# A change to a kernel

A Trainium2 kernel in raw Bass. Each change is traced through the code before it is run; then its result is given, and at the end why.

## The inputs

The reference program's inputs, by name, type and shape:

~~~text
x: float32 [16, 128, 256]
ctx_2048: float32 [16, 128, 256]
L0_attn_W_dq: float32 [256, 64]
L0_attn_W_uq: float32 [64, 256]
L0_attn_q_ln_g: float32 [64]
L0_attn_q_ln_b: float32 [64]
L0_attn_W_dkv: float32 [256, 64]
L0_attn_W_ukv: float32 [64, 512]
L0_attn_kv_ln_g: float32 [64]
L0_attn_kv_ln_b: float32 [64]
L0_attn_W_o: float32 [256, 256]
L0_xattn_ssm_kernel: float32 [16, 256]
L0_xattn_D: float32 [16]
L0_ffn_gate_w: float32 [16, 256]
L0_ffn_w13: float32 [16, 352, 256]
L0_ffn_w2: float32 [16, 256, 176]
L0_ffn_sw13: float32 [704, 256]
L0_ffn_sw2: float32 [256, 352]
~~~

## The kernel

This version passes the check below. Parts that the changes do not touch are left out, as marked.

~~~python
from contextlib import ExitStack
import concourse.bass as bass
from concourse import mybir
F32 = mybir.dt.float32
F32R = mybir.dt.float32r
BF16 = mybir.dt.bfloat16
ALU = mybir.AluOpType
ACT = mybir.ActivationFunctionType
AX_X = mybir.AxisListType.X
P = 128
B, S, D = 16, 128, 256
DC = D // P
LAT = 64
H, DH = 16, 16
HS, HD = 16, 8
E, I = 16, 176
TOP = 6
NS = 2
NE = E + NS
UC = 2 * I
NW_UP = DC * NE * UC
HCOLS = NE * I
NCH = -(-HCOLS // P)
LAST = HCOLS - (NCH - 1) * P
NW_DN = NCH * D
SL_UP, SL_DN = NW_UP // B, NW_DN // B
NG = -(-NCH // 4)
EPS = 1e-5
MASKED = -1e30
SCRATCH = 7608
PAIRS = HD * HD
TURN_AT = {0: 5, 1: 8, 2: 11, 3: 14, 4: 16}
DOWN_AT = {0: 7, 1: 10, 2: 13, 3: 16}
TAIL_TURN_AT = {5: 1, 6: 3}
TAIL_DOWN_AT = {4: 0, 5: 3, 6: 5}
CONV_AT = {0: 1, 1: 2, 2: 4, 3: 6}
MIX_AT = {0: 3, 1: 4, 2: 6, 3: 7}
class Tile:
    def __init__(self, n, p, half):
        self.n, self.p, self.half = n, p, half
def fixed(n):
    return Tile(n, n % 2, n // 2)
def looped(k, off):
    return Tile(k * 2 + off, off % 2, k + off // 2)
def later(t):
    return Tile(t.n + 1, 1 - t.p, t.half + t.p)
def wait(eng, sem, value):
    if not isinstance(value, int) or value > 0:
        eng.wait_ge(sem, value)
class Chain:
    def __init__(self, eng, sem, base):
        self.eng, self.sem, self.base, self.k = eng, sem, base, 0
    def link(self, ins):
        ins.then_inc(self.sem, 1)
        self.k += 1
        self.eng.wait_ge(self.sem, self.base + self.k)
    def close(self, links):
        assert self.k == links, (self.k, links)
def build(nc, x, ctx_t, lat_down, lat_gb, lat_up, w_o, toep, gate_w, w_up, w_dn, out):
    x2_dram = nc.dram_tensor("x2_scratch", (B * S, D), F32).ap()
    x2_heads = x2_dram.rearrange("(b h i) d -> h b i d", b=B, h=HS)
    out_heads = out.rearrange("b (h i) d -> h b i d", h=HS)
    with ExitStack() as ctx:
        def sb(name, shape, dt=F32):
            return ctx.enter_context(nc.sbuf_tensor(name, shape, dt))
        def bank(name):
            return ctx.enter_context(nc.psum_tensor(name, [P, 512], F32))
        def sem(name):
            return ctx.enter_context(nc.semaphore(name))
        wu_hi = sb("wu_hi", [P, NW_UP], F32R)
        wu_lo = sb("wu_lo", [P, NW_UP], F32R)
        wd_hi = sb("wd_hi", [P, NW_DN], F32R)
        wd_lo = sb("wd_lo", [P, NW_DN], F32R)
        gw_hi = sb("gw_hi", [P, DC * E], F32R)
        gw_lo = sb("gw_lo", [P, DC * E], F32R)
        ident = sb("ident", [P, P])
        ident_b = sb("ident_b", [P, P], BF16)
        causal = sb("causal", [P, 4 * P], BF16)
        half_neg = sb("half_neg", [P, 2])
        eps = sb("eps", [P, 2])
        gb = sb("gb", [P, 2])
        with nc.sbuf_tensor("keys_blocks", [P, 4 * 4 * P], F32) as keys_blocks:
            kT = keys_blocks[:, :]
        kv_hi = sb("kv_hi", [P, DC, B * PAIRS], F32R)
        hT_hi = sb("hT_hi", [P, 4, P], F32R)
        hT_lo = sb("hT_lo", [P, 4, P], F32R)
        kv_lo = sb("kv_lo", [P, DC, B * PAIRS], F32R)
        t_hi = sb("t_hi", [P, 2 * P], F32R)
        t_lo = sb("t_lo", [P, 2 * P], F32R)
        xT_hi = sb("xT_hi", [P, 2, DC, P], F32R)
        xT_lo = sb("xT_lo", [P, 2, DC, P], F32R)
        st = sb("st", [P, 2, 6])
        mv = sb("mv", [P, 2])
        ve = sb("ve", [P, 2])
        rstd = sb("rstd", [P, 2])
        mv2 = sb("mv2", [P, 2, 2])
        rstd2 = sb("rstd2", [P, 2])
        nmax = sb("nmax", [P, H])
        rden = sb("rden", [P, H])
        held = sb("held", [P, 1])
        g_max = sb("g_max", [P, 1])
        g_sum = sb("g_sum", [P, 2])
        g_exp = sb("g_exp", [P, E])
        g_score = sb("g_score", [P, E + 8 - TOP])
        g_rest = sb("g_rest", [P, E + 8 - TOP])
        g_top = sb("g_top", [P, 8])
        g_sel = sb("g_sel", [P, E])
        comb = sb("comb", [P, 2, NE])
        scratch = sb("scratch", [P, SCRATCH])
        at = {"a": 0, "b": 0}
        def carve(stage, cols):
            first = at[stage]
            at[stage] += cols
            assert at[stage] <= SCRATCH
            return scratch[:, first:first + cols]
        stage_up = carve("a", SL_UP)
        stage_dn = carve("a", SL_DN)
        x_in = carve("a", D)
        xn = carve("a", D)
        xnT = carve("a", D)
        w_lat = carve("a", DC * 2 * LAT)
        lat_n = carve("a", 2 * LAT)
        latT = carve("a", P)
        qT = carve("a", DC * P)
        probs = carve("a", 2 * 4 * P)
        probsT = carve("a", 2 * 4 * P)
        x_res = carve("a", D)
        vals = carve("a", H * (DH + 1)).rearrange("p (h c) -> p h c", h=H)
        att = carve("a", D)
        attT = carve("a", D)
        gw = attT[:, 0:DC * E]
        w_latup = carve("a", 4 * D)
        w_out = carve("a", DC * D)
        toep_in = carve("b", 2 * P + 1)
        ctx_in = carve("b", D)
        kv = carve("b", B * PAIRS)
# ... lines 137 to 153 left out
        conv_b = banks[5:7]
        misc_b = banks[7]
        consts_loaded = sem("consts_loaded")
        consts_made = sem("consts_made")
# ... lines 158 to 175 left out
        q_taken = sem("q_taken")
        kT_zeroed = sem("kT_zeroed")
        k_taken = sem("k_taken")
        v_taken = sem("v_taken")
# ... lines 180 to 188 left out
        attT_ready = sem("attT_ready")
        proj_done = sem("proj_done")
        x2_made = sem("x2_made")
        x2_stored = sem("x2_stored")
        attn_vec = sem("attn_vec")
        attn_pool = sem("attn_pool")
        x2_loaded = sem("x2_loaded")
        ctx_loaded = sem("ctx_loaded")
        toep_loaded = sem("toep_loaded")
        q_stats = sem("q_stats")
        q_rstd = sem("q_rstd")
        q_normed = sem("q_normed")
        q_turned = sem("q_turned")
        qT_ready = sem("qT_ready")
        kv_made = sem("kv_made")
        kv_hi_ready = sem("kv_hi_ready")
        kv_lo_ready = sem("kv_lo_ready")
        toep_made = sem("toep_made")
        toep_hi_ready = sem("toep_hi_ready")
        toep_lo_ready = sem("toep_lo_ready")
        conv_done = sem("conv_done")
        conv_taken = sem("conv_taken")
        conv_mixed = sem("conv_mixed")
        conv_turned = sem("conv_turned")
        x3_made = sem("x3_made")
        x3_stats = sem("x3_stats")
        x3_rstd = sem("x3_rstd")
        x3_normed = sem("x3_normed")
        x3_turned = sem("x3_turned")
        xT_hi_ready = sem("xT_hi_ready")
        xT_lo_ready = sem("xT_lo_ready")
        gate_done = sem("gate_done")
        gate_max = sem("gate_max")
        gate_exp = sem("gate_exp")
        up_done = sem("up_done")
        silu_done = sem("silu_done")
        h_made = sem("h_made")
        h_turned = sem("h_turned")
        hT_hi_ready = sem("hT_hi_ready")
        hT_lo_ready = sem("hT_lo_ready")
        down_read = sem("down_read")
        out_made = sem("out_made")
        out_stored = sem("out_stored")
        front_vec = sem("front_vec")
        front_pool = sem("front_pool")
        ATTN_CONSTS = 6
        FRONT_LINKS = 13
        def hold(value):
            if not isinstance(value, int):
                nc.vector.memset(held[:, :], 0.0)
        block = ctx.enter_context(nc.Block())
        def all_tiles(eng, tile):
            tile(fixed(0), None, fixed(1), fixed(2))
            with eng.Fori(0, (HS - 4) // 2) as k:
                for o in (1, 2):
                    tile(looped(k, o), looped(k, o - 1), looped(k, o + 1), looped(k, o + 2))
            tile(fixed(HS - 3), fixed(HS - 4), fixed(HS - 2), fixed(HS - 1))
            tile(fixed(HS - 2), fixed(HS - 3), fixed(HS - 1), None)
            tile(fixed(HS - 1), fixed(HS - 2), None, None)
        @block.sync
        def _(sp):
            def load_x(b):
                wait(sp, x_normed, b)
                sp.dma_start(x_in, x[b]).then_inc(x_loaded, 16)
            def load_stage(b):
                wait(sp, weights_split, b * 4)
                sp.dma_start(stage_up, w_up[:, bass.ds(b * SL_UP, SL_UP)]).then_inc(stage_loaded, 16)
                sp.dma_start(stage_dn, w_dn[:, bass.ds(b * SL_DN, SL_DN)]).then_inc(stage_loaded, 16)
            def load_res(b):
                wait(sp, x2_stored, b * 16)
                sp.dma_start(x_res, x[b]).then_inc(xres_loaded, 16)
            def store_x2(b):
                sp.wait_ge(x2_made, b + 1)
                sp.dma_start(x2_dram[bass.ds(b * S, S), :], x_res).then_inc(x2_stored, 16)
# ... lines 263 to 270 left out
            def batch(b):
                load_x(b + 2)
                store_x2(b - 1)
                load_res(b)
                load_stage(b + 2)
# ... lines 276 to 283 left out
            def load_x2(t):
                wait(sp, x3_made, t.n)
                sp.dma_start(x2_in, x2_heads[t.n]).then_inc(x2_loaded, 16)
            def load_toep(t):
                wait(sp, toep_lo_ready, t.n)
                sp.dma_start(toep_in, toep[t.n]).then_inc(toep_loaded, 16)
            def load_ctx(t):
                wait(sp, kv_made, t.n * 2)
                sp.dma_start(ctx_in, ctx_t[t.n]).then_inc(ctx_loaded, 16)
            def store_out(t):
                sp.wait_ge(out_made, t.n + 1)
                sp.dma_start(out_heads[t.n], x3[t.p]).then_inc(out_stored, 16)
# ... lines 296 to 298 left out
            store_x2(B - 2)
            load_res(B - 1)
            load_ctx(fixed(1))
            load_toep(fixed(1))
            store_x2(B - 1)
            sp.wait_ge(x2_stored, 16 * B)
            load_x2(fixed(0))
            load_x2(fixed(1))
            load_ctx(fixed(2))
            def tile(t, prev, nxt, after):
                if after:
                    load_toep(after)
                if prev:
                    store_out(prev)
                if after:
                    load_x2(after)
                    if not (isinstance(after.n, int) and after.n == HS - 1):
                        load_ctx(later(after))
            all_tiles(sp, tile)
            store_out(fixed(HS - 1))
            sp.wait_ge(out_stored, 16 * HS)
        @block.gpsimd
        def _(pool):
            g = nc.gpsimd
            g.memset(half_neg[:, :], -0.5).then_inc(attn_pool, 1)
            g.memset(eps[:, :], EPS).then_inc(attn_pool, 1)
            g.memset(ident[:, :], 0.0).then_inc(attn_pool, 1)
            g.memset(ident_b[:, :], 0.0).then_inc(attn_pool, 1)
            g.memset(causal[:, :], 0.0).then_inc(attn_pool, 1)
            g.memset(comb[:, :, E:NE], 1.0).then_inc(attn_pool, 1)
            g.memset(g_score[:, E:], -1.0).then_inc(attn_pool, 1)
            g.memset(vals[:, :, DH:DH + 1], 1.0).then_inc(attn_pool, 1)
            g.memset(kT, 0.0).then_inc(kT_zeroed, 1)
            pool.wait_ge(attn_pool, 8)
            g.affine_select(out=ident[:, :], in_=ident[:, :], compare_op=ALU.not_equal, fill=1.0, base=0,
                            pattern=[[-1, P]], channel_multiplier=1).then_inc(consts_made, 1)
            g.affine_select(out=ident_b[:, :], in_=ident_b[:, :], compare_op=ALU.not_equal, fill=1.0, base=0,
                            pattern=[[-1, P]], channel_multiplier=1).then_inc(consts_made, 1)
            g.affine_select(out=causal[:, :].rearrange("p (h k) -> p h k", h=4),
                            in_=causal[:, :].rearrange("p (h k) -> p h k", h=4), compare_op=ALU.is_ge,
                            fill=MASKED, base=0, pattern=[[0, 4], [-1, P]],
                            channel_multiplier=1).then_inc(consts_made, 1)
            pool.wait_ge(consts_loaded, 16 * 5)
            g.tensor_copy(gw_hi[:, :], gw).then_inc(gw_split, 1)
            pool.wait_ge(gw_split, 1)
            g.tensor_tensor(gw_lo[:, :], gw, gw_hi[:, :].bitcast(F32), ALU.subtract).then_inc(gw_split, 1)
            def rstd_x(b):
                pool.wait_ge(x_stats, b + 1)
                g.tensor_tensor(ve[:, 0:1], mv[:, 1:2], eps[:, 0:1], ALU.add).then_inc(attn_pool, 1)
                pool.wait_ge(attn_pool, b * 2 + 9)
                g.tensor_tensor(rstd[:, 0:1], ve[:, 0:1], half_neg[:, 0:1], ALU.pow).then_inc(x_rstd, 1)
            def rstd_lat(b):
                pool.wait_ge(x_rstd, b + 1)
                pool.wait_ge(lat_stats, b + 1)
                g.tensor_tensor(ve[:, :], mv2[:, :, 1], eps[:, :], ALU.add).then_inc(attn_pool, 1)
                pool.wait_ge(attn_pool, b * 2 + 10)
                g.tensor_tensor(rstd2[:, :], ve[:, :], half_neg[:, :], ALU.pow).then_inc(lat_rstd, 1)
            def split_up(b):
                pool.wait_ge(stage_loaded, b * 32 + 32)
                up = bass.ds(b * SL_UP, SL_UP)
                g.tensor_copy(wu_hi[:, up], stage_up).then_inc(weights_split, 1)
                pool.wait_ge(weights_split, b * 4 + 1)
                g.tensor_tensor(wu_lo[:, up], stage_up, wu_hi[:, up].bitcast(F32),
                                ALU.subtract).then_inc(weights_split, 1)
            def split_dn(b):
                dn = bass.ds(b * SL_DN, SL_DN)
                g.tensor_copy(wd_hi[:, dn], stage_dn).then_inc(weights_split, 1)
                pool.wait_ge(weights_split, b * 4 + 3)
                g.tensor_tensor(wd_lo[:, dn], stage_dn, wd_hi[:, dn].bitcast(F32),
                                ALU.subtract).then_inc(weights_split, 1)
            rstd_x(0)
            rstd_lat(0)
            rstd_x(1)
            split_up(0)
            split_dn(0)
            with pool.Fori(0, B - 2) as b:
                rstd_lat(b + 1)
                rstd_x(b + 2)
                split_up(b + 1)
                split_dn(b + 1)
            rstd_lat(B - 1)
            split_up(B - 1)
            split_dn(B - 1)
            def rstd_of(t, stats, done):
                pool.wait_ge(stats, t.n + 1)
                g.tensor_tensor(ve[:, 0:1], mv[:, 1:2], eps[:, 0:1], ALU.add).then_inc(front_pool, 1)
                pool.wait_ge(front_pool, t.n * 2 + (1 if done is q_rstd else 2))
                g.tensor_tensor(rstd[:, 0:1], ve[:, 0:1], half_neg[:, 0:1], ALU.pow).then_inc(done, 1)
            def make_kv(t, lc):
                if lc == 0:
                    pool.wait_ge(ctx_loaded, t.n * 16 + 16)
                c = ctx_in[:, lc * P:(lc + 1) * P].rearrange("p (b i) -> p b i", b=B)
                shape = [P, B, HD, HD]
                wait(pool, kv_lo_ready, t.n * 2 + lc)
                g.tensor_tensor(kv.rearrange("p (b j i) -> p b j i", b=B, j=HD), c.unsqueeze(3).broadcast_to(shape),
                                c.unsqueeze(2).broadcast_to(shape), ALU.mult).then_inc(kv_made, 1)
            def kv_rest(t, lc):
                pool.wait_ge(kv_hi_ready, t.n * 2 + lc + 1)
                g.tensor_tensor(kv_lo[:, lc, :], kv, kv_hi[:, lc, :].bitcast(F32),
                                ALU.subtract).then_inc(kv_lo_ready, 1)
            def tile(t, prev, nxt, after):
                if after:
                    make_kv(after, 0)
                    kv_rest(after, 0)
                if nxt:
                    rstd_of(nxt, x3_stats, x3_rstd)
                if after:
                    make_kv(after, 1)
                    rstd_of(after, q_stats, q_rstd)
                    kv_rest(after, 1)
            make_kv(fixed(1), 0)
            rstd_of(fixed(0), q_stats, q_rstd)
            kv_rest(fixed(1), 0)
            rstd_of(fixed(0), x3_stats, x3_rstd)
            make_kv(fixed(1), 1)
            rstd_of(fixed(1), q_stats, q_rstd)
            kv_rest(fixed(1), 1)
            all_tiles(pool, tile)
        @block.scalar
        def _(act):
            a = nc.scalar
            def take_xnT(b):
                act.wait_ge(xn_turned, b + 1)
                wait(act, lat_done, b)
                a.copy(xnT, front_b[:, 0:D]).then_inc(xnT_ready, 1)
            def take_latT(b):
                act.wait_ge(lat_turned, b + 1)
                a.activation(latT, front_b[:, 3 * P:4 * P], ACT.Identity, bias=gb[:, 1:2],
                             scale=gb[:, 0:1]).then_inc(latT_ready, 1)
            def take_k(b):
                act.wait_ge(k_done, b + 1)
                wait(act, scores_done, b * 4)
                for r in range(4):
                    rows = slice(32 * r, 32 * r + 32)
                    a.copy(kT[rows, 4 * P * r:4 * P * (r + 1)], front_b[rows, :]).then_inc(k_taken, 1)
            def exps(b, r):
                act.wait_ge(row_max, b * 4 + r + 1)
                wait(act, p_turned, b * 4 + r - 1)
                for s in range(4 * r, 4 * r + 4):
                    ins = a.activation(probs[:, (s % 8) * P:(s % 8 + 1) * P], score_b[r][:, (s % 4) * P:(s % 4 + 1) * P],
                                       ACT.Exp, bias=nmax[:, s:s + 1])
                ins.then_inc(exp_done, 1)
            def take_attT(b):
                act.wait_ge(att_turned, b + 1)
                a.copy(attT, proj_b[:, 0:D]).then_inc(attT_ready, 1)
            def batch(b, n1, n2):
                exps(b, 2)
                if isinstance(b, int) and b == 0:
                    act.wait_ge(gw_split, 2)
                else:
                    take_attT(b - 1)
                exps(b, 3)
                if n1 is not None:
                    take_latT(n1)
                    take_k(n1)
                act.wait_ge(p_turned, b * 4 + 4)
                act.wait_ge(weighed, b * 4 + 2)
                a.copy(probsT[:, 4 * P:8 * P], score_b[3][:, :]).then_inc(pT_taken_s, 1)
                if n1 is not None:
                    exps(n1, 0)
                    exps(n1, 1)
                if n2 is not None:
                    take_xnT(n2)
            act.wait_ge(consts_loaded, 16 * 5)
            take_xnT(0)
            take_latT(0)
            act.wait_ge(kT_zeroed, 1)
            take_k(0)
            exps(0, 0)
            exps(0, 1)
            take_xnT(1)
            batch(0, 1, 2)
            with act.Fori(1, B - 2) as b:
                batch(b, b + 1, b + 2)
            batch(B - 2, B - 1, None)
            batch(B - 1, None, None)
            def kv_round(t, lc):
                act.wait_ge(kv_made, t.n * 2 + lc + 1)
                wait(act, conv_done, t.n * 4)
                src = kv_first if isinstance(t.n, int) and t.n == 0 and lc == 1 else kv
                a.copy(kv_hi[:, lc, :], src).then_inc(kv_hi_ready, 1)
            def take_qT(t):
                act.wait_ge(q_turned, t.n + 1)
                wait(act, conv_mixed, t.n * 4)
                a.copy(xqT, misc_b[:, 0:D]).then_inc(qT_ready, 1)
            def toep_round(t):
                act.wait_ge(toep_made, t.n + 1)
                wait(act, conv_done, t.n * 4)
                a.copy(t_hi[:, :], toep_in[:, 0:2 * P]).then_inc(toep_hi_ready, 1)
            def x3T_round(t):
                act.wait_ge(x3_turned, t.n + 1)
                a.copy(xT_hi[:, t.p, :, :], misc_b[:, 0:D].rearrange("p (c n) -> p c n", c=DC)).then_inc(xT_hi_ready, 1)
            def gate_exponent(t):
                act.wait_ge(gate_max, t.n + 1)
                a.activation(g_exp[:, :], misc_b[:, D:D + E], ACT.Exp, bias=g_max[:, 0:1]).then_inc(gate_exp, 1)
            def silu(t, e):
                act.wait_ge(up_done, t.n * NE + e + 1)
                a.activation(sil[:, (e % 3) * I:(e % 3 + 1) * I], up_b[e % 3][:, 0:I], ACT.Silu).then_inc(silu_done, 1)
            def h_round(t, grp):
                act.wait_ge(h_turned, t.n * NG + grp + 1)
                wait(act, down_read, t.n * NG + grp)
                n = min(4, NCH - 4 * grp)
                rows = P if grp < NG - 1 else LAST
                a.copy(hT_hi[0:rows, 0:n, :],
                       turn_b[0:rows, 0:n * P].rearrange("p (c n) -> p c n", c=n)).then_inc(hT_hi_ready, 1)
            def tile(t, prev, nxt, after):
                for e in range(NE):
                    silu(t, e)
                    for grp, s in TAIL_TURN_AT.items():
                        if prev and s == e:
                            h_round(prev, grp)
                    for grp, s in TURN_AT.items():
                        if s == e:
                            h_round(t, grp)
                    if nxt and e == 1:
                        take_qT(nxt)
                    if after and e == 7:
                        kv_round(after, 0)
                    if after and e == 10:
                        toep_round(after)
                    if nxt and e == 12:
                        x3T_round(nxt)
                    if after and e == 13:
                        kv_round(after, 1)
                    if nxt and e == 14:
                        gate_exponent(nxt)
            toep_round(fixed(0))
            kv_round(fixed(0), 0)
            kv_round(fixed(0), 1)
            take_attT(B - 1)
            take_qT(fixed(0))
            kv_round(fixed(1), 0)
            toep_round(fixed(1))
            x3T_round(fixed(0))
            gate_exponent(fixed(0))
            kv_round(fixed(1), 1)
            all_tiles(act, tile)
            h_round(fixed(HS - 1), 5)
            h_round(fixed(HS - 1), 6)
        @block.vector
        def _(dve):
            v = nc.vector
            def x_statistics(b):
                dve.wait_ge(x_loaded, b * 16 + 16)
                v.bn_stats(st[:, 0, :], x_in).then_inc(attn_vec, 1)
                dve.wait_ge(attn_vec, {0: 1, 1: 3}[b] if isinstance(b, int) and b < 2 else b * 3 - 1)
                hold(b)
                v.bn_aggr(mv[:, :], st[:, 0, :]).then_inc(x_stats, 1)
            def norm_x(b):
                dve.wait_ge(x_rstd, b + 1)
                wait(dve, xn_turned, b)
                v.tensor_scalar(xn, x_in, mv[:, 0:1], rstd[:, 0:1], ALU.subtract, ALU.mult).then_inc(x_normed, 1)
            def lat_statistics(b):
                dve.wait_ge(lat_done, b + 1)
                for i in range(2):
                    ins = v.bn_stats(st[:, i, :], front_b[:, 2 * P + i * LAT:2 * P + (i + 1) * LAT])
                ins.then_inc(attn_vec, 1)
                dve.wait_ge(attn_vec, 2 if isinstance(b, int) and b == 0 else b * 3 + 1)
                hold(b)
                for i in range(2):
                    ins = v.bn_aggr(mv2[:, i, :], st[:, i, :])
                ins.then_inc(lat_stats, 1)
            def norm_lat(b):
                dve.wait_ge(lat_rstd, b + 1)
                wait(dve, lat_turned, b)
                for i in range(2):
                    ins = v.tensor_scalar(lat_n[:, i * LAT:(i + 1) * LAT],
                                          front_b[:, 2 * P + i * LAT:2 * P + (i + 1) * LAT],
                                          mv2[:, i, 0:1], rstd2[:, i:i + 1], ALU.subtract, ALU.mult)
                ins.then_inc(lat_normed, 1)
            def take_q(b):
                dve.wait_ge(q_done, b + 1)
                wait(dve, scores_done, b * 4)
                v.tensor_scalar(qT, qv_b[:, 0:D], float(DH) ** -0.5, None, ALU.mult).then_inc(q_taken, 1)
            def take_v(b):
                wait(dve, weighed, b * 4)
                v.tensor_copy(vals[:, :, 0:DH],
                              qv_b[:, D:2 * D].rearrange("p (h c) -> p h c", h=H)).then_inc(v_taken, 1)
            def take_pT(b, r):
                dve.wait_ge(p_turned, b * 4 + r + 1)
                wait(dve, weighed, b * 4 + r - 1)
                v.tensor_copy(probsT[:, (r % 2) * 4 * P:(r % 2 + 1) * 4 * P], score_b[r][:, :]).then_inc(pT_taken_v, 1)
            def row_maxima(b):
                for r in range(4):
                    dve.wait_ge(scores_done, b * 4 + r + 1)
                    wait(dve, exp_done, b * 4 + r - 3)
                    v.tensor_reduce(nmax[:, 4 * r:4 * r + 4], score_b[r][:, :].rearrange("p (h k) -> p h k", h=4),
                                    AX_X, ALU.max, negate=True).then_inc(row_max, 1)
            def take_proj(b):
                dve.wait_ge(proj_done, b + 1)
                dve.wait_ge(xres_loaded, b * 16 + 16)
                v.tensor_tensor(x_res, proj_b[:, D:2 * D], x_res, ALU.add).then_inc(x2_made, 1)
            def norm_att(b, links):
                dve.wait_ge(weighed, b * 4 + 4)
                o = pv_b[:, 0:H * (DH + 1)].rearrange("p (h c) -> p h c", h=H)
                v.reciprocal(rden[:, :], o[:, :, DH]).then_inc(attn_vec, 1)
                dve.wait_ge(attn_vec, links)
                wait(dve, att_turned, b)
                v.tensor_tensor(att.rearrange("p (h c) -> p h c", h=H), o[:, :, 0:DH],
                                rden[:, :].unsqueeze(2).broadcast_to([P, H, DH]), ALU.mult).then_inc(att_normed, 1)
            def batch(b, n1, n2):
                before = not isinstance(b, int) or b > 0
                if before:
                    norm_att(b - 1, b * 3 + (3 if n1 is not None else 2))
                take_v(b)
                take_pT(b, 0)
                if n1 is not None:
                    lat_statistics(n1)
                take_pT(b, 1)
                if n1 is not None:
                    norm_lat(n1)
                if n2 is not None:
                    x_statistics(n2)
                if before:
                    take_proj(b - 1)
                take_pT(b, 2)
                if n1 is not None:
                    take_q(n1)
                if n2 is not None:
                    norm_x(n2)
                if n1 is not None:
                    row_maxima(n1)
            x_statistics(0)
# ... lines 622 to 633 left out
            def statistics(src, done, chain):
                chain.link(v.bn_stats(st[:, 0, :], src))
                hold(chain.base)
                v.bn_aggr(mv[:, :], st[:, 0, :]).then_inc(done, 1)
            def q_statistics(t, chain):
                dve.wait_ge(x2_loaded, t.n * 16 + 16)
                statistics(x2_in, q_stats, chain)
            def norm_q(t):
                dve.wait_ge(q_rstd, t.n + 1)
                v.tensor_scalar(xq, x2_in, mv[:, 0:1], rstd[:, 0:1], ALU.subtract, ALU.mult).then_inc(q_normed, 1)
            def toep_diag(t):
                w = toep_in
                dve.wait_ge(toep_loaded, t.n * 16 + 16)
                v.scalar_tensor_tensor(out=w[:, 0:P], in0=ident[:, :], scalar=w[:, 2 * P:2 * P + 1], in1=w[:, 0:P],
                                       op0=ALU.mult, op1=ALU.add).then_inc(toep_made, 1)
            def toep_rest(t):
                dve.wait_ge(toep_hi_ready, t.n + 1)
                v.tensor_tensor(t_lo[:, :], toep_in[:, 0:2 * P], t_hi[:, :].bitcast(F32),
                                ALU.subtract).then_inc(toep_lo_ready, 1)
            def mix(t, u):
                lc, n = divmod(u, 2)
                if u == 0:
                    dve.wait_ge(qT_ready, t.n + 1)
                dve.wait_ge(conv_done, t.n * 4 + u + 1)
                wait(dve, conv_mixed, t.n * 4 + u)
                shape = [P, B // 2, HD, HD]
                m = mixed.rearrange("p (b j i) -> p b j i", b=B // 2, j=HD)
                q = xqT[:, lc * P + n * 64:lc * P + (n + 1) * 64].rearrange("p (b i) -> p b i", b=B // 2)
                v.tensor_tensor(m, conv_b[u % 2][:, :].rearrange("p (b j i) -> p b j i", b=B // 2, j=HD),
                                q.unsqueeze(2).broadcast_to(shape), ALU.mult).then_inc(conv_taken, 1)
                dve.wait_ge(conv_taken, t.n * 4 + u + 1)
                v.tensor_reduce(conv_o[:, lc * P + n * 64:lc * P + (n + 1) * 64],
                                mixed.rearrange("p (o i) -> p o i", i=HD),
                                AX_X, ALU.add).then_inc(conv_mixed, 1)
            def make_x3(t, chain):
                dve.wait_ge(conv_turned, t.n + 1)
                wait(dve, out_stored, t.n * 16 - 16)
                v.tensor_tensor(x3[t.p], misc_b[:, 0:D], x2_in, ALU.add).then_inc(x3_made, 1)
                dve.wait_ge(x3_made, t.n + 1)
                statistics(x3[t.p], x3_stats, chain)
            def norm_x3(t):
                dve.wait_ge(x3_rstd, t.n + 1)
                v.tensor_scalar(x3n, x3[t.p], mv[:, 0:1], rstd[:, 0:1], ALU.subtract, ALU.mult).then_inc(x3_normed, 1)
            def x3T_rest(t):
                dve.wait_ge(xT_hi_ready, t.n + 1)
                v.tensor_tensor(xT_lo[:, t.p, :, :], misc_b[:, 0:D].rearrange("p (c n) -> p c n", c=DC),
                                xT_hi[:, t.p, :, :].bitcast(F32), ALU.subtract).then_inc(xT_lo_ready, 1)
            def gate_maximum(t):
                dve.wait_ge(gate_done, t.n + 1)
                v.tensor_reduce(g_max[:, :], misc_b[:, D:D + E], AX_X, ALU.max, negate=True).then_inc(gate_max, 1)
            def gate_top(t, chain):
                dve.wait_ge(gate_exp, t.n + 1)
                chain.link(v.reduce_sum(g_sum[:, 0:1], g_exp[:, :], AX_X))
                chain.link(v.reciprocal(g_sum[:, 1:2], g_sum[:, 0:1]))
                chain.link(v.tensor_scalar(g_score[:, 0:E], g_exp[:, :], g_sum[:, 1:2], None, ALU.mult))
                hold(chain.base)
                chain.link(v.max(g_top[:, :], g_score[:, 0:E]))
                chain.link(v.memset(g_top[:, TOP:8], -1.0))
            def gate_weights(t, chain):
                hold(chain.base)
                chain.link(v.match_replace(g_rest[:, :], g_top[:, :], g_score[:, :], 0.0))
                chain.link(v.tensor_tensor(g_sel[:, :], g_score[:, 0:E], g_rest[:, 0:E], ALU.subtract))
                chain.link(v.reduce_sum(g_sum[:, 0:1], g_sel[:, :], AX_X))
                chain.link(v.tensor_scalar(g_sum[:, 0:1], g_sum[:, 0:1], 1e-20, None, ALU.add))
                chain.link(v.reciprocal(g_sum[:, 1:2], g_sum[:, 0:1]))
                chain.link(v.tensor_scalar(comb[:, t.p, 0:E], g_sel[:, :], g_sum[:, 1:2], None, ALU.mult))
            def hidden(t, e):
                dve.wait_ge(silu_done, t.n * NE + e + 1)
                grp = (I * (e + 1) - 1) // 512
                wait(dve, h_turned, t.n * NG - NG + grp + 1)
                v.scalar_tensor_tensor(out=hid[:, e * I:(e + 1) * I], in0=sil[:, (e % 3) * I:(e % 3 + 1) * I],
                                       scalar=comb[:, t.p, e:e + 1], in1=up_b[e % 3][:, I:2 * I],
                                       op0=ALU.mult, op1=ALU.mult).then_inc(h_made, 1)
            def h_rest(t, grp):
                dve.wait_ge(hT_hi_ready, t.n * NG + grp + 1)
                n = min(4, NCH - 4 * grp)
                rows = P if grp < NG - 1 else LAST
                v.tensor_tensor(hT_lo[0:rows, 0:n, :], turn_b[0:rows, 0:n * P].rearrange("p (c n) -> p c n", c=n),
                                hT_hi[0:rows, 0:n, :].bitcast(F32), ALU.subtract).then_inc(hT_lo_ready, 1)
            def finish(t):
                dve.wait_ge(down_read, t.n * NG + NG)
                v.tensor_tensor(x3[t.p], down_b[:, 0:D], x3[t.p], ALU.add).then_inc(out_made, 1)
            def tile(t, prev, nxt, after):
                chain = Chain(dve, front_vec, nxt.n * FRONT_LINKS + 1) if nxt else None
                for e in range(NE):
                    hidden(t, e)
                    for grp, s in TAIL_TURN_AT.items():
                        if prev and s == e:
                            h_rest(prev, grp)
                    for grp, s in TURN_AT.items():
                        if s == e:
                            h_rest(t, grp)
                    if prev and e == 6:
                        finish(prev)
                    for u, s in MIX_AT.items():
                        if nxt and s == e:
                            mix(nxt, u)
                    if nxt and e == 9:
                        make_x3(nxt, chain)
                    if nxt and e == 10:
                        norm_x3(nxt)
                    if after and e == 9:
                        toep_diag(after)
                    if after and e == 11:
                        toep_rest(after)
                    if nxt and e == 12:
                        x3T_rest(nxt)
                    if after and e == 13:
                        q_statistics(after, chain)
                    if nxt and e == 14:
                        gate_maximum(nxt)
                    if after and e == 14:
                        norm_q(after)
                    if nxt and e == 15:
                        gate_top(nxt, chain)
                    if nxt and e == 16:
                        gate_weights(nxt, chain)
                        chain.close(FRONT_LINKS if after else FRONT_LINKS - 1)
            def first_kv(lc, dst):
                c = ctx_in[:, lc * P:(lc + 1) * P].rearrange("p (b i) -> p b i", b=B)
                shape = [P, B, HD, HD]
                v.tensor_tensor(dst.rearrange("p (b j i) -> p b j i", b=B, j=HD), c.unsqueeze(3).broadcast_to(shape),
                                c.unsqueeze(2).broadcast_to(shape), ALU.mult).then_inc(kv_made, 1)
            def first_kv_rest(lc, src):
                dve.wait_ge(kv_hi_ready, lc + 1)
                v.tensor_tensor(kv_lo[:, lc, :], src, kv_hi[:, lc, :].bitcast(F32),
                                ALU.subtract).then_inc(kv_lo_ready, 1)
# ... lines 761 to 794 left out
        def _(pe):
            mm = nc.tensor.matmul
            def turn_x(b):
                pe.wait_ge(x_normed, b + 1)
                wait(pe, k_taken, b * 4)
                for c in range(DC):
                    ins = nc.tensor.transpose(front_b[:, c * P:(c + 1) * P], xn[:, c * P:(c + 1) * P], ident[:, :])
                ins.then_inc(xn_turned, 1)
            def latents(b):
                pe.wait_ge(xnT_ready, b + 1)
                for c in range(DC):
                    ins = mm(front_b[:, 2 * P:3 * P], xnT[:, c * P:(c + 1) * P], w_lat[:, c * P:(c + 1) * P],
                             start=(c == 0), stop=(c == DC - 1))
                ins.then_inc(lat_done, 1)
            def turn_lat(b):
                pe.wait_ge(lat_normed, b + 1)
                nc.tensor.transpose(front_b[:, 3 * P:4 * P], lat_n, ident[:, :]).then_inc(lat_turned, 1)
            def keys(b):
                pe.wait_ge(latT_ready, b + 1)
                for slot in range(2 * DC):
                    ins = mm(front_b[:, slot * P:(slot + 1) * P], w_latup[:, 2 * D + slot * P:2 * D + (slot + 1) * P],
                             latT, start=True, stop=True)
                ins.then_inc(k_done, 1)
            def values(b):
                pe.wait_ge(latT_ready, b + 1)
                wait(pe, q_taken, b)
                wait(pe, v_taken, b)
                mm(qv_b[:, D:2 * D], latT, w_latup[:, D:2 * D], start=True, stop=True)
            def queries(b):
                for c in range(DC):
                    ins = mm(qv_b[:, c * P:(c + 1) * P], w_latup[:, c * P:(c + 1) * P], latT, start=True, stop=True)
                ins.then_inc(q_done, 1)
            def scores(b, r):
# ... lines 828 to 839 left out
                ins.then_inc(scores_done, 1)
            def turn_p(b, r):
                pe.wait_ge(exp_done, b * 4 + r + 1)
                for s in range(4):
                    ins = nc.tensor.transpose(score_b[r][:, s * P:(s + 1) * P],
                                              probs[:, (4 * (r % 2) + s) * P:(4 * (r % 2) + s + 1) * P], ident[:, :])
                ins.then_inc(p_turned, 1)
            def weigh(b, r):
                if r == 0:
                    pe.wait_ge(v_taken, b + 1)
                    wait(pe, att_normed, b)
                if r < 3:
                    pe.wait_ge(pT_taken_v, b * 3 + r + 1)
                else:
                    pe.wait_ge(pT_taken_s, b + 1)
                for s in range(4):
                    h = 8 * (s // 2) + 2 * r + s % 2
                    o = h * (DH + 1)
                    q = (4 * (r % 2) + s) * P
                    ins = mm(pv_b[:, o:o + DH + 1], probsT[:, q:q + P], vals[:, h, :], start=True, stop=True)
                ins.then_inc(weighed, 1)
            def project_turn(b):
                pe.wait_ge(att_normed, b + 1)
                wait(pe, x2_made, b)
                for c in range(DC):
                    ins = nc.tensor.transpose(proj_b[:, c * P:(c + 1) * P], att[:, c * P:(c + 1) * P], ident[:, :])
                ins.then_inc(att_turned, 1)
            def project(b):
                pe.wait_ge(attT_ready, b + 1)
                for c in range(DC):
                    ins = mm(proj_b[:, D:2 * D], attT[:, c * P:(c + 1) * P], w_out[:, c * D:(c + 1) * D],
                             start=(c == 0), stop=(c == DC - 1))
                ins.then_inc(proj_done, 1)
            def batch(b, n1, n2):
                before = not isinstance(b, int) or b > 0
                turn_p(b, 0)
                if before:
                    project_turn(b - 1)
                if n1 is not None:
                    latents(n1)
                turn_p(b, 1)
                if before:
                    project(b - 1)
                weigh(b, 0)
                turn_p(b, 2)
                if n1 is not None:
                    turn_lat(n1)
                turn_p(b, 3)
                if n1 is not None:
                    values(n1)
                    queries(n1)
                    keys(n1)
                weigh(b, 1)
                if n1 is not None:
                    scores(n1, 0)
                    scores(n1, 1)
                weigh(b, 2)
                if n1 is not None:
                    scores(n1, 2)
                    scores(n1, 3)
                weigh(b, 3)
                if n2 is not None:
                    turn_x(n2)
            pe.wait_ge(consts_loaded, 16 * 5)
            pe.wait_ge(consts_made, 3)
            turn_x(0)
            latents(0)
            turn_lat(0)
            values(0)
            queries(0)
            keys(0)
            for r in range(4):
                scores(0, r)
            turn_x(1)
            batch(0, 1, 2)
            with pe.Fori(1, B - 2) as b:
                batch(b, b + 1, b + 2)
            batch(B - 2, B - 1, None)
            batch(B - 1, None, None)
            project_turn(B - 1)
            project(B - 1)
            def three(out_ap, stat, mov, first, last):
                (s_hi, s_lo), (m_hi, m_lo) = stat, mov
                mm(out_ap, s_hi, m_hi, start=first, stop=False)
                mm(out_ap, s_hi, m_lo, start=False, stop=False)
                return mm(out_ap, s_lo, m_hi, start=False, stop=last)
            def turn_q(t):
                pe.wait_ge(q_normed, t.n + 1)
                wait(pe, gate_exp, t.n)
                for c in range(DC):
                    ins = nc.tensor.transpose(misc_b[:, c * P:(c + 1) * P], xq[:, c * P:(c + 1) * P], ident[:, :])
                ins.then_inc(q_turned, 1)
            def conv(t, u):
                lc, n = divmod(u, 2)
                if u == 0:
                    pe.wait_ge(toep_lo_ready, t.n + 1)
                    pe.wait_ge(kv_lo_ready, t.n * 2 + 2)
                wait(pe, conv_taken, t.n * 4 + u - 1)
                cols = slice(n * 512, (n + 1) * 512)
                for mc in range(lc + 1):
                    tap = slice((lc - mc) * P, (lc - mc + 1) * P)
                    ins = three(conv_b[u % 2][:, :], (t_hi[:, tap], t_lo[:, tap]),
                                (kv_hi[:, mc, cols], kv_lo[:, mc, cols]), mc == 0, mc == lc)
                ins.then_inc(conv_done, 1)
            def turn_conv(t):
                pe.wait_ge(conv_mixed, t.n * 4 + 4)
                pe.wait_ge(qT_ready, t.n + 1)
                for c in range(DC):
                    ins = nc.tensor.transpose(misc_b[:, c * P:(c + 1) * P], conv_o[:, c * P:(c + 1) * P], ident[:, :])
                ins.then_inc(conv_turned, 1)
            def turn_x3(t):
                pe.wait_ge(x3_normed, t.n + 1)
                for c in range(DC):
                    ins = nc.tensor.transpose(misc_b[:, c * P:(c + 1) * P], x3n[:, c * P:(c + 1) * P], ident[:, :])
                ins.then_inc(x3_turned, 1)
            def gate(t):
                pe.wait_ge(xT_lo_ready, t.n + 1)
                for c in range(DC):
                    ins = three(misc_b[:, D:D + E], (xT_hi[:, t.p, c, :], xT_lo[:, t.p, c, :]),
                                (gw_hi[:, c * E:(c + 1) * E], gw_lo[:, c * E:(c + 1) * E]), c == 0, c == DC - 1)
                ins.then_inc(gate_done, 1)
            def up(t, e):
                if e == 0:
                    pe.wait_ge(xT_lo_ready, t.n + 1)
                wait(pe, h_made, t.n * NE + e - 2)
                for c in range(DC):
                    o = (c * NE + e) * UC
                    ins = three(up_b[e % 3][:, 0:UC], (xT_hi[:, t.p, c, :], xT_lo[:, t.p, c, :]),
                                (wu_hi[:, o:o + UC], wu_lo[:, o:o + UC]), c == 0, c == DC - 1)
                ins.then_inc(up_done, 1)
            def turn_h(t, grp):
                last_expert = (min(512 * (grp + 1), HCOLS) - 1) // I
                pe.wait_ge(h_made, t.n * NE + last_expert + 1)
                wait(pe, hT_lo_ready, t.n * NG + grp)
                for j in range(4 * grp, min(4 * grp + 4, NCH)):
                    rows = P if j < NCH - 1 else LAST
                    ins = nc.tensor.transpose(turn_b[0:rows, (j % 4) * P:(j % 4 + 1) * P], hid[:, j * P:j * P + rows],
                                              ident[:, :])
                ins.then_inc(h_turned, 1)
            def down(t, grp):
                pe.wait_ge(hT_lo_ready, t.n * NG + grp + 1)
                if grp == 0:
                    wait(pe, out_made, t.n)
                for j in range(4 * grp, min(4 * grp + 4, NCH)):
                    rows = P if j < NCH - 1 else LAST
                    ins = three(down_b[:, 0:D], (hT_hi[0:rows, j % 4, :], hT_lo[0:rows, j % 4, :]),
                                (wd_hi[0:rows, j * D:(j + 1) * D], wd_lo[0:rows, j * D:(j + 1) * D]),
                                j == 0, j == NCH - 1)
                ins.then_inc(down_read, 1)
            def tile(t, prev, nxt, after):
                for e in range(NE):
                    up(t, e)
                    for grp, s in TAIL_DOWN_AT.items():
                        if prev and s == e:
                            down(prev, grp)
                    for grp, s in DOWN_AT.items():
                        if s == e:
                            down(t, grp)
                    if nxt and e == 1:
                        turn_q(nxt)
                    for grp, s in TAIL_TURN_AT.items():
                        if prev and s == e:
                            turn_h(prev, grp)
                    for grp, s in TURN_AT.items():
                        if s == e:
                            turn_h(t, grp)
                    for u, s in CONV_AT.items():
                        if nxt and s == e:
                            conv(nxt, u)
                    if nxt and e == 9:
                        turn_conv(nxt)
                    if nxt and e == 12:
                        turn_x3(nxt)
                    if nxt and e == 13:
                        gate(nxt)
# ... lines 1015 to 1032 left out
def kernel(x, ctx_2048, L0_attn_W_dq, L0_attn_W_uq, L0_attn_q_ln_g, L0_attn_q_ln_b, L0_attn_W_dkv, L0_attn_W_ukv,
           L0_attn_kv_ln_g, L0_attn_kv_ln_b, L0_attn_W_o, L0_xattn_ssm_kernel, L0_xattn_D, L0_ffn_gate_w,
           L0_ffn_w13, L0_ffn_w2, L0_ffn_sw13, L0_ffn_sw2):
    import numpy as np
    import concourse.bacc as bacc
    from concourse.bass_utils import run_bass_kernel_spmd
    f = np.float32
    a = {k: np.asarray(w) for k, w in dict(
# ... lines 1041 to 1044 left out
    def chunked(w):
        return np.ascontiguousarray(w.reshape(-1, P, w.shape[1]).transpose(1, 0, 2).reshape(P, -1))
# ... lines 1047 to 1069 left out
    args = [nc.dram_tensor(k, w.shape, F32, kind="ExternalInput").ap() for k, w in arrays.items()]
    out = nc.dram_tensor("out_x", (B, S, D), F32, kind="ExternalOutput").ap()
# ... lines 1072 to 1075 left out
~~~

## The check

Each version is built for the chip and then run in the instruction-level simulator with its race detector on. The run must end, and the outputs must be finite and agree with the reference within bounds. A version can fail by a data race, a semaphore race, a deadlock, NaN or inf, wrong values, a read of memory that it has not written, or a refusal by the build. The simulator fills memory that was never written with NaN and refuses most reads of bytes that still belong to an earlier tile. The race detector takes semaphore waits and drains, with what follows from them, as order. Queue order serves between TensorE's matmuls and transposes, except in the row-tile case below; on another engine it does not order a compute instruction's write after an earlier compute instruction's read, whatever the distance. It also counts as data races, when nothing orders them, two engines on one PSUM bank and 32-partition quadrant, reads included; two matmuls from different row tiles of one tiling mode into one bank and quadrant; and two Pool instructions in which different Q7 cores both read or both write the same 16 partitions, the cores being counted from each operand's start partition. A wait on an engine's compute instruction covers its earlier compute instructions. Most reads of SBUF or PSUM bytes last written under another tensor's name are refused, padding included.

## Change 1, to the kernel above

~~~diff
--- before.py
+++ after.py
@@ -1,3 +1,4 @@
+import math
 from contextlib import ExitStack
 import concourse.bass as bass
 from concourse import mybir
@@ -34,7 +35,7 @@
 TAIL_TURN_AT = {5: 1, 6: 3}
 TAIL_DOWN_AT = {4: 0, 5: 3, 6: 5}
 CONV_AT = {0: 1, 1: 2, 2: 4, 3: 6}
-MIX_AT = {0: 3, 1: 4, 2: 6, 3: 7}
+MIX_AT = {0: 2, 1: 4, 2: 6, 3: 7}
 class Tile:
     def __init__(self, n, p, half):
         self.n, self.p, self.half = n, p, half
@@ -100,6 +101,8 @@
         held = sb("held", [P, 1])
         g_max = sb("g_max", [P, 1])
         g_sum = sb("g_sum", [P, 2])
+        euler = sb("euler", [P, E])
+        g_z = sb("g_z", [P, E])
         g_exp = sb("g_exp", [P, E])
         g_score = sb("g_score", [P, E + 8 - TOP])
         g_rest = sb("g_rest", [P, E + 8 - TOP])
@@ -219,6 +222,7 @@
         xT_lo_ready = sem("xT_lo_ready")
         gate_done = sem("gate_done")
         gate_max = sem("gate_max")
+        gate_shifted = sem("gate_shifted")
         gate_exp = sem("gate_exp")
         up_done = sem("up_done")
         silu_done = sem("silu_done")
@@ -329,6 +333,7 @@
             g.memset(g_score[:, E:], -1.0).then_inc(attn_pool, 1)
             g.memset(vals[:, :, DH:DH + 1], 1.0).then_inc(attn_pool, 1)
             g.memset(kT, 0.0).then_inc(kT_zeroed, 1)
+            g.memset(euler[:, :], math.e).then_inc(kT_zeroed, 1)
             pool.wait_ge(attn_pool, 8)
             g.affine_select(out=ident[:, :], in_=ident[:, :], compare_op=ALU.not_equal, fill=1.0, base=0,
                             pattern=[[-1, P]], channel_multiplier=1).then_inc(consts_made, 1)
@@ -396,6 +401,9 @@
                 pool.wait_ge(kv_hi_ready, t.n * 2 + lc + 1)
                 g.tensor_tensor(kv_lo[:, lc, :], kv, kv_hi[:, lc, :].bitcast(F32),
                                 ALU.subtract).then_inc(kv_lo_ready, 1)
+            def gate_exponent(t):
+                pool.wait_ge(gate_shifted, t.n + 1)
+                g.tensor_tensor(g_exp[:, :], euler[:, :], g_z[:, :], ALU.pow).then_inc(gate_exp, 1)
             def tile(t, prev, nxt, after):
                 if after:
                     make_kv(after, 0)
@@ -405,6 +413,9 @@
                 if after:
                     make_kv(after, 1)
                     rstd_of(after, q_stats, q_rstd)
+                if nxt:
+                    gate_exponent(nxt)
+                if after:
                     kv_rest(after, 1)
             make_kv(fixed(1), 0)
             rstd_of(fixed(0), q_stats, q_rstd)
@@ -412,6 +423,7 @@
             rstd_of(fixed(0), x3_stats, x3_rstd)
             make_kv(fixed(1), 1)
             rstd_of(fixed(1), q_stats, q_rstd)
+            gate_exponent(fixed(0))
             kv_rest(fixed(1), 1)
             all_tiles(pool, tile)
         @block.scalar
@@ -488,9 +500,6 @@
             def x3T_round(t):
                 act.wait_ge(x3_turned, t.n + 1)
                 a.copy(xT_hi[:, t.p, :, :], misc_b[:, 0:D].rearrange("p (c n) -> p c n", c=DC)).then_inc(xT_hi_ready, 1)
-            def gate_exponent(t):
-                act.wait_ge(gate_max, t.n + 1)
-                a.activation(g_exp[:, :], misc_b[:, D:D + E], ACT.Exp, bias=g_max[:, 0:1]).then_inc(gate_exp, 1)
             def silu(t, e):
                 act.wait_ge(up_done, t.n * NE + e + 1)
                 a.activation(sil[:, (e % 3) * I:(e % 3 + 1) * I], up_b[e % 3][:, 0:I], ACT.Silu).then_inc(silu_done, 1)
@@ -520,8 +529,6 @@
                         x3T_round(nxt)
                     if after and e == 13:
                         kv_round(after, 1)
-                    if nxt and e == 14:
-                        gate_exponent(nxt)
             toep_round(fixed(0))
             kv_round(fixed(0), 0)
             kv_round(fixed(0), 1)
@@ -530,7 +537,6 @@
             kv_round(fixed(1), 0)
             toep_round(fixed(1))
             x3T_round(fixed(0))
-            gate_exponent(fixed(0))
             kv_round(fixed(1), 1)
             all_tiles(act, tile)
             h_round(fixed(HS - 1), 5)
@@ -681,6 +687,9 @@
             def gate_maximum(t):
                 dve.wait_ge(gate_done, t.n + 1)
                 v.tensor_reduce(g_max[:, :], misc_b[:, D:D + E], AX_X, ALU.max, negate=True).then_inc(gate_max, 1)
+                dve.wait_ge(gate_max, t.n + 1)
+                v.tensor_tensor(g_z[:, :], misc_b[:, D:D + E], g_max[:, 0:1].broadcast_to([P, E]),
+                                ALU.add).then_inc(gate_shifted, 1)
             def gate_top(t, chain):
                 dve.wait_ge(gate_exp, t.n + 1)
                 chain.link(v.reduce_sum(g_sum[:, 0:1], g_exp[:, :], AX_X))
@@ -873,17 +882,17 @@
             def batch(b, n1, n2):
                 before = not isinstance(b, int) or b > 0
                 turn_p(b, 0)
+                if n1 is not None:
+                    latents(n1)
                 if before:
                     project_turn(b - 1)
-                if n1 is not None:
-                    latents(n1)
                 turn_p(b, 1)
                 if before:
                     project(b - 1)
                 weigh(b, 0)
-                turn_p(b, 2)
                 if n1 is not None:
                     turn_lat(n1)
+                turn_p(b, 2)
                 turn_p(b, 3)
                 if n1 is not None:
                     values(n1)
@@ -925,7 +934,7 @@
                 return mm(out_ap, s_lo, m_hi, start=False, stop=last)
             def turn_q(t):
                 pe.wait_ge(q_normed, t.n + 1)
-                wait(pe, gate_exp, t.n)
+                wait(pe, gate_shifted, t.n)
                 for c in range(DC):
                     ins = nc.tensor.transpose(misc_b[:, c * P:(c + 1) * P], xq[:, c * P:(c + 1) * P], ident[:, :])
                 ins.then_inc(q_turned, 1)
~~~

### Trace

1. The hunks in order.
   - `import math`.
   - `MIX_AT`: `mix(nxt, 0)` moves from expert slot 3 to 2 (conv_b[0], mixed, conv_o).
   - New SBUF `euler` and `g_z`, 64 bytes per partition each.
   - New semaphore `gate_shifted`.
   - Pool memset of `euler`, incrementing `kT_zeroed`.
   - Pool `gate_exponent`: g_exp = euler ** g_z, increments `gate_exp`; calls in the tile and the prologue. `kv_rest(after, 1)` now follows it.
   - ACT loses `gate_exponent` and its two calls.
   - DVE `gate_maximum` gains a wait on `gate_max` and a `tensor_tensor` from misc_b into g_z, incrementing `gate_shifted`.
   - PE `batch`: `latents(n1)` goes ahead of `project_turn(b - 1)`; `turn_lat(n1)` ahead of `turn_p(b, 2)`.
   - PE `turn_q` waits on `gate_shifted` instead of `gate_exp`.

2. Can `mix(nxt, 0)` at slot 2 block what PE needs in order to feed it? Take t=5, nxt=6. DVE waits for qT_ready 7 and conv_done 25. PE at e=1 issues up(5,1), turn_q(6), turn_h(4,5), conv(6,0). up(5,1) needs h_made 5*18-1 = 89, from tile 4. turn_h(4,5) needs hT_lo_ready 4*7+5, set by h_rest(4,4) at slot 16 of tile 4. conv(6,0) needs toep_lo_ready 7, kv_lo_ready 14 and conv_taken 23, all from earlier DVE, Pool and ACT work. ACT at e=1 does silu(5,1), h_round(4,5), take_qT(6); h_round(4,5) needs h_turned, which PE gives before conv. None of it needs DVE slot 2 or later. In the first tile prev is None, so less is awaited; in the last tile nxt is None, so there is no mix. `wait(dve, conv_mixed, t.n * 4 + u)` still protects `mixed`, and the rewrite of conv_o follows make_x3's earlier wait on conv_turned. No cycle.

3. Space. Large tensors: wu 101376, wd 51200, gw 256, ident 512, ident_b 256, causal 1024, kv and hT 20480 (keys_blocks is freed and its 8192 bytes lie under kv_hi), t 2048, xT 4096, scratch 30432: 211680 bytes. The small old ones add 712, giving 212392. The new pair adds 128: 212520. Rounding each small tensor to 32 bytes adds 344, giving 212864. The Trainium skill's SBUF page puts the usable space at about 208 KiB, 212992. It fits on the printed declarations; lines 137 to 153 are left out.

4. `kT_zeroed` now gets two increments while ACT has `act.wait_ge(kT_zeroed, 1)`. Can the euler memset meet that wait first? Both are Pool instructions, kT first. The Trainium skill's PSUM page calls the Pool queue strict FIFO, and its GPSIMD page says an instruction completes when all eight cores are done. A core takes its share of euler only after its share of kT, so the first increment belongs to kT. The semaphore has one incrementing engine, no clear and no other printed waiter. The wait still means that kT is written.

5. Who orders the euler memset before its read, as consecutive Pool instructions are no barrier? Pool executes `pool.wait_ge(gw_split, 1)` on a `tensor_copy` issued after the memset. A wait on an engine's compute instruction covers its earlier compute instructions, so euler has landed long before `gate_exponent`. Each core also touches only its own 16 partitions. Closed by that gw_split wait.

6. Operand legality. `g_exp = euler ** g_z` has three fp32 SBUF operands of [128, 16]; no PSUM, which Pool cannot reach. `pow` in a Pool `tensor_tensor` already stands in `rstd_of`. The DVE add reads one PSUM tensor (misc_b) and one SBUF tensor broadcast at step 0, so the limit of one PSUM input holds. Both SBUF tensors start at partition 0.

7. Values. `negate=True` leaves -max in g_max, so g_z = logit - max ≤ 0, and e ** g_z is the same softmax numerator. Rounding e to fp32 is an error near 3e-8 relative, multiplied by |g_z|; even at |g_z| = 20 it is below 1e-6. The largest entry is e ** 0 = 1, so the sum is never zero. `match_replace` compares copies out of the same g_score, so exact matching holds.

8. Hazards on the gate buffers.
   - g_max, write then read: `dve.wait_ge(gate_max, t.n + 1)`.
   - g_max, rewritten next tile after the add read it: DVE has meanwhile passed `dve.wait_ge(gate_exp, t.n + 1)`, which Pool raises only after seeing gate_shifted. Queue order is not needed.
   - g_z, rewritten after Pool read it: the same gate_exp wait.
   - g_exp, rewritten by Pool after DVE's `reduce_sum` and `tensor_scalar`: Pool waits for the next gate_shifted, a DVE instruction after those two.
   
   For t=0, 1 and 15 the counts are gate_shifted 1, 2, 16 and gate_exp 1, 2, 16; one increment per tile each.

9. Is misc_b free when `turn_q` writes it? Its last gate reader is now the DVE add, and turn_q(t) waits for gate_shifted t, which is tile t-1's add. The reduction was already awaited before it. ACT's x3T read precedes xT_hi_ready, then xT_lo_ready, which PE awaited before `gate`. So removing ACT's read loses no needed ACT order there. For t=0 the wait is skipped, as before. Other PE writes to ACT-read memory have their own waits: turn_h by hT_lo_ready, whose `h_rest` waited on hT_hi_ready, up by h_made, whose `hidden` waited on silu_done.

10. Deadlock through Pool's new position? In tile t (after = t+2): make_kv(after,1) needs kv_lo_ready after kv_round at ACT slot 7; rstd_of(after) needs DVE slot 13; gate_exponent(nxt) needs DVE slot 14; DVE needs gate_exp at slot 15. ACT's kv_round(after,1) at slot 13 needs kv_made, raised earlier, and the conv_done count that kv_round(after,0) already waited for at slot 7. kv_rest(after,1) then follows, first needed by conv in the next tile. norm_q at slot 14 needs q_rstd, issued ahead of gate_exponent. In tile 14, after is None and Pool goes from rstd_of(15) to gate_exponent(15). No cycle.

11. Prologue: Pool does rstd_of(fixed(1), q_stats, q_rstd) before gate_exponent(fixed(0)). This needs DVE to issue q_statistics(1) before gate_top(0). Those lines (761 to 794) are left out, so this cannot be closed; the printed tile has slots 13 and 15 in that order.

12. PE reorder, b=1, n1=2. latents(2) needs xnT_ready 3, raised by ACT at the end of batch 0; it writes front_b, whose earlier ACT readers are covered by that wait and by turn_x's k_taken. turn_lat(2) needs lat_normed 3: DVE reaches norm_lat(2) after take_pT(1,1), which needs p_turned 6 and weighed 4, both before turn_lat on PE. Pool's rstd_lat(2) needs lat_stats only after earlier work. ACT's exps(1,2), take_attT(0), exps(1,3) need p_turned 5, att_turned 1, p_turned 6, all earlier. turn_p(1,2) then waits for exp_done alone. latT is rewritten after lat_turned, which PE raises after keys(1). In b=0 project_turn is absent; in b=15 latents and turn_lat are. No wait relied on turn_p(b,2) preceding lat_turned. `scores` is partly left out but unmoved.

13. Weighing. The riskiest new access is DVE's rewrite of g_z and g_max after the previous tile's readers; `dve.wait_ge(gate_exp, t.n + 1)` closes it. The remaining doubts are the unseen DVE prologue order (a hang) and the tight SBUF total. No printed line fails, so the forecast is a pass.

Verdict before the run: it passes the check (chance of passing: 82 in 100).

### Result

The version was refused by the build.

~~~text
AssertionError: ran out of SBUF while allocating tensor scratch (dt.float32[128, 7608]); need 30432B, have 30416B (base=198928, top=229344)
  line 1081, in kernel: build(nc, *args, out)
  line 112, in build: scratch = sb("scratch", [P, SCRATCH])
  line 66, in sb: return ctx.enter_context(nc.sbuf_tensor(name, shape, dt))
~~~

## Trying a fix

The message says that `scratch`, 7608 * 4 = 30432 bytes per partition, finds only 229344 - 198928 = 30416 bytes above the tensors allocated before it: 16 too few. The change adds `euler` and `g_z`, each [P, E] in fp32, 64 bytes, so 128 bytes before `scratch`. Without them the base would be 198800 and 112 bytes would stay free, hence the old version fits. Step 3 counted against 212992 bytes and took its own sum as the whole; the allocator's base and top leave less. A repair has to free at least 16 bytes without shrinking the staging areas in `scratch`. `g_z` is the one to drop: it has one writer and one reader, and that reader's result, `g_exp`, has the same shape and can be computed in place.

~~~diff
--- before.py
+++ after.py
@@ -103,5 +103,4 @@
         g_sum = sb("g_sum", [P, 2])
         euler = sb("euler", [P, E])
-        g_z = sb("g_z", [P, E])
         g_exp = sb("g_exp", [P, E])
         g_score = sb("g_score", [P, E + 8 - TOP])
@@ -404,5 +403,5 @@
             def gate_exponent(t):
                 pool.wait_ge(gate_shifted, t.n + 1)
-                g.tensor_tensor(g_exp[:, :], euler[:, :], g_z[:, :], ALU.pow).then_inc(gate_exp, 1)
+                g.tensor_tensor(g_exp[:, :], euler[:, :], g_exp[:, :], ALU.pow).then_inc(gate_exp, 1)
             def tile(t, prev, nxt, after):
                 if after:
@@ -689,5 +688,5 @@
                 v.tensor_reduce(g_max[:, :], misc_b[:, D:D + E], AX_X, ALU.max, negate=True).then_inc(gate_max, 1)
                 dve.wait_ge(gate_max, t.n + 1)
-                v.tensor_tensor(g_z[:, :], misc_b[:, D:D + E], g_max[:, 0:1].broadcast_to([P, E]),
+                v.tensor_tensor(g_exp[:, :], misc_b[:, D:D + E], g_max[:, 0:1].broadcast_to([P, E]),
                                 ALU.add).then_inc(gate_shifted, 1)
             def gate_top(t, chain):
~~~

Dropping `g_z` lowers the base by 64 to 198864 and leaves 30480 bytes for the 30432 needed. The new risk is DVE rewriting `g_exp` for the next tile: Pool's earlier write is behind the `gate_exp` wait, and the two DVE reads in `gate_top` are behind `chain.link` waits. The in-place power is elementwise within each partition. No count changes. What remains is a fault hidden by the refusal, chiefly the unprinted DVE prologue order. Chance of passing: 85 in 100.

The patched version passed the check.

The run confirms that the tensors now fit and that the in-place power passes the check; the patched version was not run on a chip. The patch cures the fault for the check. It gives up only the separate buffer for the shifted logits and adds no wait, since `dve.wait_ge(gate_exp, t.n + 1)` and the chain already order the reuse. The pass does not measure the space left over.

## Why change 1 failed

All tensors allocated before `scratch` and `scratch` itself must lie between the builder's first free byte and its top. The kernel before the change met this with 112 bytes to spare, and the change spends 128. The message gives the exact top and base; the Trainium skill's SBUF page gives only about 208 KiB usable.

On a chip. The build refuses this version, so no program exists and nothing reaches a chip.

The trace in hindsight. Step 3 went wrong: "212864 ... 212992. It fits on the printed declarations". It read "about 208 KiB" as an exact limit and left out what else the builder sets aside, then closed on a margin of 128 bytes. Its tensor sizes recount correctly. But the top is 32 bytes under 224 KiB, and the base is 112 above 16384 plus the trace's rounded 182432. Together these 144 bytes turn the 128 spare into 16 short.

The trace also mentioned lines 137 to 153; they follow the `scratch` allocation and could not cause this refusal. The sizes of all tensors that `build` allocates in front of it are printed. With a margin of only 128 bytes, the approximate limit supported no "fits". Step 13's "No printed line fails" rests on the same error: the printed allocation of `scratch` is the line that fails.

Step 11's doubt about the vector prologue is in the patched version unchanged, and that version passed.

To carry over. When a change adds SBUF tensors to a nearly full kernel, compare the added bytes with the remaining margin, and do not close a fit on an approximate limit when the margin left after the addition is no larger than what that limit leaves uncertain.
